# Attention output staging: filling the duplicate high rows of `o_b` from the SP queue, with the SP load order and the output-handoff semaphores reworked

A Trainium2 kernel in raw Bass, reviewed for correctness before it was run.

## The reference

~~~python
import numpy as np
import jax
import jax.numpy as jnp
def _softmax(x, axis=-1):
    return jax.nn.softmax(x, axis=axis)
def _gelu(x):
    return jax.nn.gelu(x, approximate=True)
def _silu(x):
    return jax.nn.silu(x)
def _sigmoid(x):
    return jax.nn.sigmoid(x)
def _layernorm(x, axis=-1, eps=1e-05):
    m = jnp.mean(x, axis=axis, keepdims=True)
    v = jnp.var(x, axis=axis, keepdims=True)
    return (x - m) / jnp.sqrt(v + eps)
def _scatter_add(tgt, idx, src, axis=0):
    return tgt.at[idx].add(src)
def _segment_sum(src, seg, n):
    return jax.ops.segment_sum(src, seg, n)
kernel_name = 'mk_hybrid_d1_jaxref_r8_0aa94e'
def setup_inputs(seed: int=0):
    np.random.seed(seed)
    _w = jnp.asarray
    def _L0_attn_a_setup():
        import jax, jax.numpy as jnp
        import numpy as np
        import math
        DIM = 256
        NH = 16
        Q_RANK = 192
        KV_RANK = 64
        D_NOPE = 128
        D_ROPE = 64
        D_V = 128
        EPS = 1e-06
        B, S = (2, 256)
        THETA = 10000.0
        def _rms_norm(x, w):
            return x * jax.lax.rsqrt(jnp.mean(x * x, axis=-1, keepdims=True) + EPS) * w
        def _rope_cos_sin(seq_len, d):
            inv_freq = 1.0 / THETA ** (jnp.arange(0, d, 2, dtype=jnp.float32) / d)
            t = jnp.arange(seq_len, dtype=jnp.float32)
            freqs = jnp.outer(t, inv_freq)
            return (jnp.cos(freqs), jnp.sin(freqs))
        def _apply_rope(x, cos, sin):
            x1 = x[..., 0::2]
            x2 = x[..., 1::2]
            c = cos[None, :, None, :]
            s = sin[None, :, None, :]
            o1 = x1 * c - x2 * s
            o2 = x1 * s + x2 * c
            return jnp.stack([o1, o2], axis=-1).reshape(x.shape)
        if __name__ == '__main__':
            inp = setup_inputs()
            y = jax.jit(reference)(**inp)
            print(y.shape, y.dtype)
        key = jax.random.key(seed)
        ks = jax.random.split(key, 10)
        sd = 0.02
        return {'x': jax.random.normal(ks[0], (B, S, DIM), dtype=jnp.float32), 'wq_down': jax.random.normal(ks[1], (Q_RANK, DIM), dtype=jnp.float32) * sd, 'wq_up': jax.random.normal(ks[2], (NH * D_NOPE, Q_RANK), dtype=jnp.float32) * sd, 'wq_rope': jax.random.normal(ks[3], (NH * D_ROPE, Q_RANK), dtype=jnp.float32) * sd, 'q_norm_w': jnp.ones((Q_RANK,), dtype=jnp.float32), 'wkv_down': jax.random.normal(ks[4], (KV_RANK, DIM), dtype=jnp.float32) * sd, 'kv_norm_w': jnp.ones((KV_RANK,), dtype=jnp.float32), 'wkv_up': jax.random.normal(ks[5], (NH * (D_NOPE + D_V), KV_RANK), dtype=jnp.float32) * sd, 'wk_rope': jax.random.normal(ks[6], (D_ROPE, DIM), dtype=jnp.float32) * sd, 'wo': jax.random.normal(ks[7], (DIM, NH * D_V), dtype=jnp.float32) * sd}
    _L0_attn_a_in = _L0_attn_a_setup()
    def _L0_attn_b_setup():
        import jax, jax.numpy as jnp
        import numpy as np
        D_MODEL = 256
        N_HEADS = 32
        HEAD_DIM = D_MODEL // N_HEADS
        B, T = (4, 512)
        def _reference_tuple_inner(x, W_in, W_out, log_A, W_dt, b_dt):
            Bsz, Tlen, D = x.shape
            H, hd = log_A.shape
            xp = jnp.einsum('btd,ed->bte', x, W_in)
            dt = jax.nn.softplus(jnp.einsum('btd,hd->bth', xp, W_dt) + b_dt)
            A_cont = -jnp.exp(log_A)
            a = jnp.exp(dt[..., None] * A_cont)
            xh = xp.reshape(Bsz, Tlen, H, hd)
            def combine(c1, c2):
                a1, u1 = c1
                a2, u2 = c2
                return (a1 * a2, a2 * u1 + u2)
            _, ys = jax.lax.associative_scan(combine, (a, xh), axis=1)
            s = ys[:, -1]
            y = jnp.einsum('btd,ed->bte', ys.reshape(Bsz, Tlen, D), W_out)
            return (y, s)
        key = jax.random.key(seed)
        ks = jax.random.split(key, 6)
        return {'x': jax.random.normal(ks[0], (B, T, D_MODEL), dtype=jnp.float32), 'W_in': jax.random.normal(ks[1], (D_MODEL, D_MODEL), dtype=jnp.float32) * (1.0 / np.sqrt(D_MODEL)), 'W_out': jax.random.normal(ks[2], (D_MODEL, D_MODEL), dtype=jnp.float32) * (1.0 / np.sqrt(D_MODEL)), 'log_A': jax.random.normal(ks[3], (N_HEADS, HEAD_DIM), dtype=jnp.float32) * 0.02, 'W_dt': jax.random.normal(ks[4], (N_HEADS, D_MODEL), dtype=jnp.float32) * (1.0 / np.sqrt(D_MODEL)), 'b_dt': jax.random.normal(ks[5], (N_HEADS,), dtype=jnp.float32) * 0.02}
    _L0_attn_b_in = _L0_attn_b_setup()
    def _L0_ffn_setup():
        import jax, jax.numpy as jnp
        import numpy as np
        HIDDEN = 256
        INTER = 688
        LUT_SIZE = 16
        def _ghost_linear(x, idx, lut):
            w = lut[idx]
            return jnp.einsum('bsh,oh->bso', x, w)
        key = jax.random.key(seed)
        k_x, k_lut, k_g, k_u, k_d = jax.random.split(key, 5)
        x = jax.random.normal(k_x, (2, 512, HIDDEN), dtype=jnp.float32)
        lut = jax.random.normal(k_lut, (LUT_SIZE,), dtype=jnp.float32) * 0.02
        gate_idx = jax.random.randint(k_g, (INTER, HIDDEN), 0, LUT_SIZE, dtype=jnp.int32)
        up_idx = jax.random.randint(k_u, (INTER, HIDDEN), 0, LUT_SIZE, dtype=jnp.int32)
        down_idx = jax.random.randint(k_d, (HIDDEN, INTER), 0, LUT_SIZE, dtype=jnp.int32)
        return {'x': x, 'lut': lut, 'gate_idx': gate_idx, 'up_idx': up_idx, 'down_idx': down_idx}
    _L0_ffn_in = _L0_ffn_setup()
    _d = {'L0_attn_a_x': _L0_attn_a_in['x'], 'L0_attn_a_wq_down': _L0_attn_a_in['wq_down'], 'L0_attn_a_wq_up': _L0_attn_a_in['wq_up'], 'L0_attn_a_wq_rope': _L0_attn_a_in['wq_rope'], 'L0_attn_a_q_norm_w': _L0_attn_a_in['q_norm_w'], 'L0_attn_a_wkv_down': _L0_attn_a_in['wkv_down'], 'L0_attn_a_kv_norm_w': _L0_attn_a_in['kv_norm_w'], 'L0_attn_a_wkv_up': _L0_attn_a_in['wkv_up'], 'L0_attn_a_wk_rope': _L0_attn_a_in['wk_rope'], 'L0_attn_a_wo': _L0_attn_a_in['wo'], 'L0_attn_b_W_in': _L0_attn_b_in['W_in'], 'L0_attn_b_W_out': _L0_attn_b_in['W_out'], 'L0_attn_b_log_A': _L0_attn_b_in['log_A'], 'L0_attn_b_W_dt': _L0_attn_b_in['W_dt'], 'L0_attn_b_b_dt': _L0_attn_b_in['b_dt'], 'L0_ffn_lut': _L0_ffn_in['lut'], 'L0_ffn_gate_idx': _L0_ffn_in['gate_idx'], 'L0_ffn_up_idx': _L0_ffn_in['up_idx'], 'L0_ffn_down_idx': _L0_ffn_in['down_idx']}
    _x0 = _d['L0_attn_a_x']
    _d['L0_attn_a_x'] = jax.random.normal(jax.random.fold_in(jax.random.key(seed), 1), (4, 512, 256), dtype=_x0.dtype)
    del _x0
    return _d
def reference(L0_attn_a_x, L0_attn_a_wq_down, L0_attn_a_wq_up, L0_attn_a_wq_rope, L0_attn_a_q_norm_w, L0_attn_a_wkv_down, L0_attn_a_kv_norm_w, L0_attn_a_wkv_up, L0_attn_a_wk_rope, L0_attn_a_wo, L0_attn_b_W_in, L0_attn_b_W_out, L0_attn_b_log_A, L0_attn_b_W_dt, L0_attn_b_b_dt, L0_ffn_lut, L0_ffn_gate_idx, L0_ffn_up_idx, L0_ffn_down_idx):
    def _L0_attn_a_ref(x, wq_down, wq_up, wq_rope, q_norm_w, wkv_down, kv_norm_w, wkv_up, wk_rope, wo):
        import jax, jax.numpy as jnp
        import numpy as np
        import math
        DIM = 256
        NH = 16
        Q_RANK = 192
        KV_RANK = 64
        D_NOPE = 128
        D_ROPE = 64
        D_V = 128
        EPS = 1e-06
        B, S = (2, 256)
        THETA = 10000.0
        def _rms_norm(x, w):
            return x * jax.lax.rsqrt(jnp.mean(x * x, axis=-1, keepdims=True) + EPS) * w
        def _rope_cos_sin(seq_len, d):
            inv_freq = 1.0 / THETA ** (jnp.arange(0, d, 2, dtype=jnp.float32) / d)
            t = jnp.arange(seq_len, dtype=jnp.float32)
            freqs = jnp.outer(t, inv_freq)
            return (jnp.cos(freqs), jnp.sin(freqs))
        def _apply_rope(x, cos, sin):
            x1 = x[..., 0::2]
            x2 = x[..., 1::2]
            c = cos[None, :, None, :]
            s = sin[None, :, None, :]
            o1 = x1 * c - x2 * s
            o2 = x1 * s + x2 * c
            return jnp.stack([o1, o2], axis=-1).reshape(x.shape)
        if __name__ == '__main__':
            inp = setup_inputs()
            y = jax.jit(reference)(**inp)
            print(y.shape, y.dtype)
        bs, seq_len, _ = x.shape
        q_c = _rms_norm(x @ wq_down.T, q_norm_w)
        q_nope = (q_c @ wq_up.T).reshape(bs, seq_len, NH, D_NOPE)
        q_pe = (q_c @ wq_rope.T).reshape(bs, seq_len, NH, D_ROPE)
        kv_c = _rms_norm(x @ wkv_down.T, kv_norm_w)
        kv_up = (kv_c @ wkv_up.T).reshape(bs, seq_len, NH, D_NOPE + D_V)
        k_nope = kv_up[..., :D_NOPE]
        v = kv_up[..., D_NOPE:]
        k_rope_shared = (x @ wk_rope.T).reshape(bs, seq_len, 1, D_ROPE)
        cos, sin = _rope_cos_sin(seq_len, D_ROPE)
        q_pe = _apply_rope(q_pe, cos, sin)
        k_rope_shared = _apply_rope(k_rope_shared, cos, sin)
        k_rope = jnp.broadcast_to(k_rope_shared, (bs, seq_len, NH, D_ROPE))
        q = jnp.concatenate([q_nope, q_pe], axis=-1)
        k = jnp.concatenate([k_nope, k_rope], axis=-1)
        scale = 1.0 / math.sqrt(D_NOPE + D_ROPE)
        scores = jnp.einsum('bqhd,bkhd->bhqk', q, k) * scale
        causal = jnp.tril(jnp.ones((seq_len, seq_len), dtype=bool))
        scores = jnp.where(causal[None, None], scores, -jnp.inf)
        probs = jax.nn.softmax(scores.astype(jnp.float32), axis=-1).astype(q.dtype)
        out = jnp.einsum('bhqk,bkhd->bqhd', probs, v)
        out = out.reshape(bs, seq_len, NH * D_V)
        return out @ wo.T
    def _L0_attn_b_ref(x, W_in, W_out, log_A, W_dt, b_dt):
        import jax, jax.numpy as jnp
        import numpy as np
        D_MODEL = 256
        N_HEADS = 32
        HEAD_DIM = D_MODEL // N_HEADS
        B, T = (4, 512)
        def _reference_tuple_inner(x, W_in, W_out, log_A, W_dt, b_dt):
            Bsz, Tlen, D = x.shape
            H, hd = log_A.shape
            xp = jnp.einsum('btd,ed->bte', x, W_in)
            dt = jax.nn.softplus(jnp.einsum('btd,hd->bth', xp, W_dt) + b_dt)
            A_cont = -jnp.exp(log_A)
            a = jnp.exp(dt[..., None] * A_cont)
            xh = xp.reshape(Bsz, Tlen, H, hd)
            def combine(c1, c2):
                a1, u1 = c1
                a2, u2 = c2
                return (a1 * a2, a2 * u1 + u2)
            _, ys = jax.lax.associative_scan(combine, (a, xh), axis=1)
            s = ys[:, -1]
            y = jnp.einsum('btd,ed->bte', ys.reshape(Bsz, Tlen, D), W_out)
            return (y, s)
        return _reference_tuple_inner(x, W_in, W_out, log_A, W_dt, b_dt)[0]
    def _L0_ffn_ref(x, lut, gate_idx, up_idx, down_idx):
        import jax, jax.numpy as jnp
        import numpy as np
        HIDDEN = 256
        INTER = 688
        LUT_SIZE = 16
        def _ghost_linear(x, idx, lut):
            w = lut[idx]
            return jnp.einsum('bsh,oh->bso', x, w)
        gate = _ghost_linear(x, gate_idx, lut)
        up = _ghost_linear(x, up_idx, lut)
        h = jax.nn.silu(gate) * up
        return _ghost_linear(h, down_idx, lut)
    x = L0_attn_a_x
    x = x + _L0_attn_a_ref(_layernorm(x, axis=-1), L0_attn_a_wq_down, L0_attn_a_wq_up, L0_attn_a_wq_rope, L0_attn_a_q_norm_w, L0_attn_a_wkv_down, L0_attn_a_kv_norm_w, L0_attn_a_wkv_up, L0_attn_a_wk_rope, L0_attn_a_wo)
    x = x + _L0_ffn_ref(_layernorm(x, axis=-1), L0_ffn_lut, L0_ffn_gate_idx, L0_ffn_up_idx, L0_ffn_down_idx)
    x = x + _L0_attn_b_ref(_layernorm(x, axis=-1), L0_attn_b_W_in, L0_attn_b_W_out, L0_attn_b_log_A, L0_attn_b_W_dt, L0_attn_b_b_dt)
    x = x + _L0_ffn_ref(_layernorm(x, axis=-1), L0_ffn_lut, L0_ffn_gate_idx, L0_ffn_up_idx, L0_ffn_down_idx)
    return x
_drawn_inputs = setup_inputs
def setup_inputs(seed=0):
    import zlib
    import numpy as np
    out = dict(_drawn_inputs(seed))
    spreads = {'L0_attn_a_q_norm_w': (1.0, 0.6), 'L0_attn_a_kv_norm_w': (1.0, 0.6)}
    factors = {'L0_attn_a_wq_down': 8.0,
     'L0_attn_a_wq_up': 8.0,
     'L0_attn_a_wq_rope': 8.0,
     'L0_attn_a_wk_rope': 8.0,
     'L0_attn_b_log_A': 8.0,
     'L0_attn_b_b_dt': 8.0}
    for name, (base, spread) in spreads.items():
        noise = np.random.default_rng([zlib.crc32(name.encode()), seed]).standard_normal(out[name].shape)
        drawn = base * np.exp(spread * noise) if base else spread * noise
        out[name] = jnp.asarray(drawn.astype(out[name].dtype))
    for name, factor in factors.items():
        out[name] = (out[name] * factor).astype(out[name].dtype)
    return out
~~~

## The kernel before

This version passed the check below.

Parts that the change does not touch are left out, as marked.

~~~python
import concourse.bass as bass
from concourse import mybir
from contextlib import ExitStack
F32 = mybir.dt.float32
F32R = mybir.dt.float32r
BF16 = mybir.dt.bfloat16
I32 = mybir.dt.int32
ALU = mybir.AluOpType
ACT = mybir.ActivationFunctionType
P = 128
BATCH, SEQ, DIM = 4, 512, 256
TB = SEQ // P
CK = DIM // P
HEADS, NOPE, ROPE, DV = 16, 128, 64, 128
QR, KR = 192, 64
QB = QR - P
DOWN = QR + KR + ROPE
G = 4
UNITS = TB * (HEADS // G)
BLOCKS = (HEADS // G) * TB * (TB + 1) // 2
INTER = 688
FT = INTER // P
TAIL = INTER - FT * P
UP0 = 64
GT = 2 * FT + 1
GW = 2 * FT * P + UP0 + TAIL
LUT = 16
SM_SCALE = float(NOPE + ROPE) ** -0.5
LN_EPS, RMS_EPS = 1e-5, 1e-6
BIG = 1e30
DEPTH = 6
GAPS = 13
LEAD = 8
TOKEN_AT = (0, 2, 3, 8, 10)
NORM_AT = (1, 9)
# ... lines 36 to 54 left out
def ahead(s, b, nb):
    u, m = (s, b + 1) if s < UNITS + 4 else (s - UNITS, BATCH + 1 if nb is None else nb + 1)
    return (u, m) if m <= BATCH else (-1, None)
def token_count(b, k):
    return 1 + 14 * b + k - 4 * (b - (k == 0)) if b else 1 + k
def free_after(e, sem, count):
# ... lines 61 to 73 left out
def build(nc, x_in, wq_down, wq_up, wq_rope, q_norm_w, wkv_down, kv_norm_w, wkv_up, wk_rope, wo,
# ... lines 75 to 77 left out
    with ctx:
# ... lines 79 to 97 left out
        qn_b = keep("qn_b", [P, 1], F32)
        kvn = keep("kvn", [P, KR], F32)
        dt_bias = keep("dt_bias", [P, CK], F32)
        a_neg = keep("a_neg", [P, CK], F32)
# ... lines 102 to 126 left out
        r1 = Arena(nc, r1_at, r1_size)
        wa_hi = r1("wa_hi", [P, HEADS, 2, KR], F32R)
        wa_lo = r1("wa_lo", [P, HEADS, 2, KR], F32R)
        wb_hi = r1("wb_hi", [P, HEADS, 2, KR], F32R)
        wb_lo = r1("wb_lo", [P, HEADS, 2, KR], F32R)
        wqu_at = r1.at
        wo_a = r1("wo_a", [P, HEADS, DIM], F32R)
# ... lines 134 to 153 left out
        kt_lo = r2("kt_lo", [P, 2, SEQ], F32R)
        v_hl = r2("v_hl", [P, 2, TB, 2, KR], F32R)
        prep_at = r2.at
        q_tok = r2("q_tok", [P, 2, G, P], F32)
# ... lines 158 to 163 left out
        pt_lo = r2("pt_lo", [P, 2, G, P], F32R)
        o_a = r2("o_a", [P, 2, G, P], F32R)
        o_b = r2("o_b", [P, 2, G, P], F32R)
        r2f = Arena(nc, r2_at, r2_size)
        st_hi = r2f("st_hi", [P, CK, SEQ], F32R)
# ... lines 169 to 178 left out
        wdt_t = r2f("wdt_t", [P, CK, DIM], F32)
        ssm_nat = nc.alloc_sbuf_tensor_at("ssm_nat", [P, 3, CK, DIM], F32, offset=r2_at)
        r2p = Arena(nc, prep_at, late_at - prep_at)
        dn_nat = r2p("dn_nat", [P, 5, DIM], F32)
        wqr = r2p("wqr", [P, HEADS // 2, QR + QB], F32)
        wkn = r2p("wkn", [P, HEADS, KR], F32)
        wv2 = nc.alloc_sbuf_tensor_at("wv2", [P, HEADS, 2, KR], F32, offset=late_at - 4 * G * SEQ)
        wo_t = nc.alloc_sbuf_tensor_at("wo_t", [P, HEADS, DIM], F32, offset=late_at)
        GC = GT * DIM // 8
        hot = nc.alloc_sbuf_tensor_at("hot", [P, GC], F32, offset=lut_at)
        total = nc.alloc_sbuf_tensor_at("total", [P, GC], F32, offset=lut_at + 4 * GC)
        GU_CHUNKS, DN_CHUNKS = GT * DIM // GC, -(-CK * INTER // GC)
        bank = [nc.alloc_psum_tensor(f"bank{i}", [P, 512], F32) for i in range(8)]
        def sem(name):
            return ctx.enter_context(nc.semaphore(name))
        x_in_s = [sem(f"x_in{b}") for b in range(BATCH)]
        const_in, bias_in, ident_in, tables_in = sem("const_in"), sem("bias_in"), sem("ident_in"), sem("tables_in")
        dnat_in, ssm_in, wkn_in, wv_in, wqr_in, wo_in = (
            sem(n) for n in ("dnat_in", "ssm_in", "wkn_in", "wv_in", "wqr_in", "wo_in"))
        wqu_in = [sem(f"wqu_in{k}") for k in range(2)]
        gu_in, dn_in = sem("gu_in"), sem("dn_in")
        consts = sem("consts")
        pads = sem("pads")
        a_exp, a_ready = sem("a_exp"), sem("a_ready")
        qn_ready = sem("qn_ready")
        qu_dup, qr_dup, v_dup = sem("qu_dup"), sem("qr_dup"), sem("v_dup")
        lut_hot, lut_sum = sem("lut_hot"), sem("lut_sum")
        prep_mm, prep_act, prep_dve = sem("prep_mm"), sem("prep_act"), sem("prep_dve")
        ln_stats, ln_aggr, ln_ref, ln_norm = (
            sem(n) for n in ("ln_stats", "ln_aggr", "ln_ref", "ln_norm"))
        at_bn, at_agg, at_ref = sem("at_bn"), sem("at_agg"), sem("at_ref")
        xt_mm, xt_hi_s, xt_lo_s = sem("xt_mm"), sem("xt_hi_s"), sem("xt_lo_s")
        dp_mm, dp_cp, sq, rms_ref, tok = (
            sem(n) for n in ("dp_mm", "dp_cp", "sq", "rms_ref", "tok"))
        tok_q = sem("tok_q")
        at_mm, at_hi, at_lo = sem("at_mm"), sem("at_hi"), sem("at_lo")
        qa_mm, qa_cp, q_rope = sem("qa_mm"), sem("qa_cp"), sem("q_rope")
        qt_mm, qt_hi_s, qt_lo_s = sem("qt_mm"), sem("qt_hi_s"), sem("qt_lo_s")
        s_mm, s_max, s_exp = sem("s_mm"), sem("s_max"), sem("s_exp")
        recip_s, norm_a, norm_d = sem("recip_s"), sem("norm_a"), sem("norm_d")
        pt_mm, pt_hi_s, pt_lo_s, pv_mm = sem("pt_mm"), sem("pt_hi_s"), sem("pt_lo_s"), sem("pv_mm")
        o_hi_s, o_lo_s, y_mm = sem("o_hi_s"), sem("o_lo_s"), sem("y_mm")
        x_add, f_add, s_add = sem("x_add"), sem("f_add"), sem("s_add")
        gu_mm, silu_s, hf_s, hhi_s, hlo_s, dn_mm = (
            sem(n) for n in ("gu_mm", "silu_s", "hf_s", "hhi_s", "hlo_s", "dn_mm"))
        xp_mm, xp_cp, dt_mm, so_mm = sem("xp_mm"), sem("xp_cp"), sem("dt_mm"), sem("so_mm")
        sp_act, sp_relu, dt_sum, dec_s, scan_s = (
            sem(n) for n in ("sp_act", "sp_relu", "dt_sum", "dec_s", "scan_s"))
        y_hi_s, y_lo_s = sem("y_hi_s"), sem("y_lo_s")
        stored = sem("stored")
        block = ctx.enter_context(nc.Block())
        def t_down(c):
            def pe(e, o):
                for r, rows in ((0, P), (1, P), (2, ROPE)):
                    last = nc.tensor.transpose(o[:, r * P:r * P + rows], dn_nat[0:rows, r, c * P:(c + 1) * P],
                                               ident[0:rows, 0:rows])
                return last
            def act(e, o):
                return nc.scalar.copy(down_hi[:, c, :], o[:, 0:DOWN])
            def dve(e, o):
                return nc.vector.tensor_tensor(down_lo[:, c, :], o[:, 0:DOWN], down_hi[:, c, :], ALU.subtract)
            return pe, act, dve
        def split_scaled(o, hi, lo, s):
            def act(e, b):
                return nc.scalar.activation(hi, o(b), ACT.Copy, scale=s[:, 0:1])
            def dve(e, b):
                return nc.vector.scalar_tensor_tensor(out=lo, in0=o(b), scalar=s[:, 0:1],
                                                      in1=hi, op0=ALU.mult, op1=ALU.subtract)
            return act, dve
        def t_nope(part, k):
            hs = slice(8 * k, 8 * k + 8)
            hi, lo, s = ((wa_hi, wa_lo, qn_a), (wb_hi, wb_lo, qn_b))[part]
            def pe(e, o):
                for j in range(8):
                    last = nc.tensor.matmul(o[:, j * KR:(j + 1) * KR], wqu[:, 8 * k + j, part * P:(part + 1) * P],
                                            wkn[:, 8 * k + j, :], start=True, stop=True)
                return last
# ... lines 256 to 267 left out
        def t_wo_t(k):
# ... lines 269 to 274 left out
            def act(e, o):
                return nc.scalar.copy(wo_t[:, 2 * k, :], o[:, 0:DIM])
            def dve(e, o):
                return nc.vector.tensor_copy(wo_t[:, 2 * k + 1, :], o[:, DIM:2 * DIM])
            return pe, act, dve
        def t_ssm(j):
            def pe(e, o):
                for c in range(CK):
                    for r in range(CK):
                        last = nc.tensor.transpose(o[:, c * DIM + r * P:c * DIM + (r + 1) * P],
                                                   ssm_nat[:, j, r, c * P:(c + 1) * P], ident[:, :])
                return last
            def act(e, o):
                return nc.scalar.copy(ssm_hi[:, j, :, :], o[:, :].rearrange("p (c n) -> p c n", c=CK))
            def dve(e, o):
                return nc.vector.tensor_tensor(ssm_lo[:, j, :, :], o[:, :].rearrange("p (c n) -> p c n", c=CK),
                                               ssm_hi[:, j, :, :], ALU.subtract)
            return pe, act, dve
        def t_wdt():
            def pe(e, o):
                for c in range(CK):
                    for r in range(CK):
                        last = nc.tensor.transpose(o[:, c * DIM + r * P:c * DIM + (r + 1) * P],
                                                   ssm_nat[:, 1, r, c * P:(c + 1) * P], ident[:, :])
                return last
            def act(e, o):
                return nc.scalar.copy(wdt_t[:, 0, :], o[:, 0:DIM])
            def dve(e, o):
                return nc.vector.tensor_copy(wdt_t[:, 1, :], o[:, DIM:2 * DIM])
            return pe, act, dve
        def t_dt_in():
            def pe(e, o):
                for m in range(CK):
                    for c in range(CK):
                        last = nc.tensor.matmul(o[:, m * DIM:(m + 1) * DIM], ssm_nat[:, 0, c, m * P:(m + 1) * P],
                                                wdt_t[:, c, :], start=c == 0, stop=c == CK - 1)
                return last
            _, act, dve = t_ssm(1)
            return pe, act, dve
        def t_vo(k):
# ... lines 315 to 320 left out
            def act(e, o):
                nc.scalar.copy(wo_a[:, 2 * k:2 * k + 2, :], o[:, :].rearrange("p (h n) -> p h n", h=2))
                return nc.scalar.copy(wo_b[KR:P, 2 * k:2 * k + 2, :], o[KR:P, :].rearrange("p (h n) -> p h n", h=2))
            def dve(e, o):
                return nc.vector.tensor_tensor(wo_b[0:KR, 2 * k:2 * k + 2, :],
                                               o[0:KR, :].rearrange("p (h n) -> p h n", h=2),
                                               wo_a[0:KR, 2 * k:2 * k + 2, :], ALU.subtract)
            return pe, act, dve
        def t_gu(c, k):
# ... lines 330 to 337 left out
            def act(e, o):
                return nc.scalar.copy(gu_hi[:, c, c0:c1], o[:, 0:c1 - c0])
            def dve(e, o):
                return nc.vector.tensor_tensor(gu_lo[:, c, c0:c1], o[:, 0:c1 - c0], gu_hi[:, c, c0:c1], ALU.subtract)
            return pe, act, dve
        def t_dn(k):
# ... lines 344 to 352 left out
            def act(e, o):
                if not tail:
                    return nc.scalar.copy(dn_hi[:, 2 * k:2 * k + 2, :], o[:, :].rearrange("p (f n) -> p f n", f=2))
                nc.scalar.copy(dn_hi[:, 2 * k, :], o[:, 0:DIM])
                nc.scalar.copy(dn_hi[0:TAIL, FT, :], o[0:TAIL, DIM:2 * DIM])
                return nc.scalar.copy(dn_hi[UP0:UP0 + TAIL, FT, :], o[0:TAIL, DIM:2 * DIM])
# ... lines 359 to 367 left out
        D_TASKS = [(dnat_in, 80, t_down(c), 6 + c) for c in range(CK)]
        N_TASKS = [((qu_dup, k + 1) if p else (wqu_in[k], 16)) + (t_nope(p, k), (0, 1, 6, 7)[2 * k + p])
                   for k in range(2) for p in range(2)]
        R_TASKS = [(qr_dup, 1, t_rope(p, k), 4 + p) for k in range(2) for p in range(2)]
        Q_TASKS = N_TASKS[0:2] + R_TASKS[0:2] + N_TASKS[2:4] + R_TASKS[2:4]
        W_TASKS = [(wo_in, 16, t_wo_t(k), 4 + k % 4) for k in range(HEADS // 2)]
        V_TASKS = [(v_dup, 1, t_vo(k), 4 + k % 4) for k in range(HEADS // 2)]
        gu_sums = (LUT - 1) * GU_CHUNKS
        dn_sums = (LUT - 1) * DN_CHUNKS
        G_TASKS = [(lut_sum, gu_sums, t_gu(c, k), 2 + 2 * k + c) for k in range(3) for c in range(CK)]
        L_TASKS = [(lut_sum, gu_sums + dn_sums, t_dn(k), 4 + k) for k in range(3)]
        S_TASKS = [(ssm_in, 64, t_wdt(), 7), (ssm_in, 64, t_ssm(0), 2), (ssm_in, 64, t_ssm(2), 3),
                   (ssm_in, 64, t_dt_in(), 2)]
        TASKS = D_TASKS + Q_TASKS + W_TASKS + V_TASKS + G_TASKS + L_TASKS + S_TASKS
# ... lines 382 to 419 left out
        RSQRT = 11
# ... lines 421 to 434 left out
        LN_STEPS = TB + 1 + RSQRT + TB
# ... lines 436 to 447 left out
        REST_TILES = (BATCH - 1) * TB
# ... lines 449 to 505 left out
        def act_xt_part(p, c, o, hi=xt_hi):
            nc.scalar.wait_ge(xt_mm, 2 * p + c + 1)
            nc.scalar.copy(hi[:, c, :], o[:, :]).then_inc(xt_hi_s, 1)
        def dve_xt_part(p, c, o, hi=xt_hi, lo=xt_lo):
            nc.vector.wait_ge(xt_hi_s, 2 * p + c + 1)
# ... lines 511 to 535 left out
        STEPS = 2 * BATCH
        GU = 2 * FT + 1
# ... lines 538 to 554 left out
        primed = {
            "act": [qa_cp, s_exp],
            "dve": [tok, qt_lo_s, o_lo_s, x_add],
            "pe": [at_mm],
        }
        def prime(e, name):
# ... lines 561 to 563 left out
        def _(sp_):
            xr = x_in.rearrange("b (t p) d -> b p t d", p=P)
            outr = out.rearrange("b (t p) d -> b p t d", p=P)
            sp_.dma_start(ident[:, :], c_ident).then_inc(ident_in, 16)
            sp_.dma_start(x[:, 0:TB, :], xr[0]).then_inc(x_in_s[0], 16)
            sp_.dma_start(dn_nat[:, 0, :], wq_down[0:P, :]).then_inc(dnat_in, 16)
            sp_.dma_start(dn_nat[0:QB, 1, :], wq_down[P:QR, :]).then_inc(dnat_in, 16)
            sp_.dma_start(dn_nat[QB:QB + KR, 1, :], wkv_down[:, :]).then_inc(dnat_in, 16)
            wkr = wk_rope.rearrange("(r two) d -> two r d", two=2)
            for two in range(2):
                sp_.dma_start(dn_nat[32 * two:32 * two + 32, 2, :], wkr[two]).then_inc(dnat_in, 16)
            kvu = wkv_up.rearrange("(h two d) r -> two d h r", h=HEADS, two=2)
            sp_.dma_start(wkn[:, :, :], kvu[0]).then_inc(wkn_in, 16)
            qu = wq_up.rearrange("(h d) q -> d h q", h=HEADS)
            sp_.dma_start(wqu[:, 0:8, 0:QR], qu[:, 0:8, :]).then_inc(wqu_in[0], 16)
            sp_.dma_start(x[:, TB:2 * TB, :], xr[1]).then_inc(x_in_s[1], 16)
            qrr = wq_rope.rearrange("(g hh r two) q -> hh two r g q", hh=2, two=2, r=ROPE // 2)
            for hh in range(2):
                for two in range(2):
                    rows = slice(64 * hh + 32 * two, 64 * hh + 32 * two + 32)
                    sp_.dma_start(wqr[rows, :, 0:QR], qrr[hh, two]).then_inc(wqr_in, 16)
            for b in range(2, BATCH):
                sp_.dma_start(x[:, b * TB:(b + 1) * TB, :], xr[b]).then_inc(x_in_s[b], 16)
            sp_.dma_start(cos2[:, :, :], c_cos).then_inc(tables_in, 16)
            sp_.dma_start(sin2[:, :, :], c_sin).then_inc(tables_in, 16)
            sp_.dma_start(mask[:, :], c_mask).then_inc(tables_in, 16)
            sp_.dma_start(wqu[:, 8:16, 0:QR], qu[:, 8:16, :]).then_inc(wqu_in[1], 16)
            sp_.dma_start(wo_nat[:, :, :], wo.rearrange("(c p) d -> p c d", p=P)).then_inc(wo_in, 16)
            sp_.dma_start(wv2[:, :, 0, :], kvu[1]).then_inc(wv_in, 16)
            sp_.wait_ge(tok, token_count(BATCH, 0))
            sp_.wait_ge(at_mm, 1 + 3 * BATCH)
            sp_.dma_start(ssm_nat[:, 0, :, :], w_in.rearrange("(c p) d -> p c d", p=P)).then_inc(ssm_in, 16)
            sp_.dma_start(ssm_nat[:, 2, :, :], w_out.rearrange("(c p) d -> p c d", p=P)).then_inc(ssm_in, 16)
            hpc = P // (DIM // 32)
            for c in range(CK):
                sp_.dma_start(ssm_nat[:, 1, c, :],
                              w_dt[c * hpc:(c + 1) * hpc, :].unsqueeze(1).to_broadcast([hpc, DIM // 32, DIM]))\
                    .then_inc(ssm_in, 16)
            for b in range(BATCH):
                for t in range(TB):
                    sp_.wait_ge(f_add, BATCH * TB + b * TB + t + 1)
                    sp_.dma_start(outr[b, :, t, :], x[:, b * TB + t, :]).then_inc(stored, 16)
            sp_.wait_ge(stored, 16 * BATCH * TB)
        @block.gpsimd
        def _(pool):
            nc.gpsimd.memset(raw_gu[:, GT - 1, :].bitcast(F32), 0.0).then_inc(pads, 1)
            pool.wait_ge(pads, 1)
            pool.wait_ge(wqu_in[0], 16)
            nc.gpsimd.tensor_copy(wqu[:, 0:8, QR:QR + QB], wqu[:, 0:8, P:QR]).then_inc(qu_dup, 1)
            pool.wait_ge(wqr_in, 64)
            nc.gpsimd.tensor_copy(wqr[:, :, QR:QR + QB], wqr[:, :, P:QR]).then_inc(qr_dup, 1)
            pool.wait_ge(wqu_in[1], 16)
            nc.gpsimd.tensor_copy(wqu[:, 8:16, QR:QR + QB], wqu[:, 8:16, P:QR]).then_inc(qu_dup, 1)
            pool.wait_ge(wv_in, 16)
            nc.gpsimd.tensor_copy(wv2[:, :, 1, :], wv2[:, :, 0, :]).then_inc(v_dup, 1)
            pool.wait_ge(wo_in, 16)
            for k, src in enumerate((gate_idx, up_idx)):
                pool.dma_start(raw_gu[:, k:2 * FT:2, :],
                               src[0:FT * P, :].rearrange("(t p) d -> p t d", p=P)).then_inc(gu_in, 16)
                pool.dma_start(raw_gu[k * UP0:k * UP0 + TAIL, GT - 1, :], src[FT * P:INTER, :]).then_inc(gu_in, 16)
            pool.dma_start(raw_dn[:, :, :], down_idx.rearrange("(c p) f -> p c f", p=P)).then_inc(dn_in, 16)
            hpc = P // (DIM // 32)
            for c in range(CK):
                pool.dma_start(dt_bias[:, c:c + 1],
                               b_dt[c * hpc:(c + 1) * hpc].unsqueeze(1).unsqueeze(2).to_broadcast([hpc, DIM // 32, 1]))\
                    .then_inc(bias_in, 16)
            pool.wait_ge(const_in, 16 * 7)
# ... lines 631 to 649 left out
        def _(act):
            prime(act, "act")
            act.dma_start(qn_a[:, :], q_norm_w[0:P].unsqueeze(1)).then_inc(const_in, 16)
            for k in range(2):
                act.dma_start(qn_b[k * QB:(k + 1) * QB, :], q_norm_w[P:QR].unsqueeze(1)).then_inc(const_in, 16)
            act.dma_start(kvn[:, :], kv_norm_w.unsqueeze(0).to_broadcast([P, KR])).then_inc(const_in, 16)
            act.dma_start(lut[:, :], lut_in.unsqueeze(0).to_broadcast([P, LUT])).then_inc(const_in, 16)
            for c in range(CK):
                act.dma_start(a_neg[:, c:c + 1], log_a.rearrange("h (e a) -> (h e) a", a=1)[c * P:(c + 1) * P, :])\
                    .then_inc(const_in, 16)
            act.wait_ge(consts, 1)
            nc.scalar.copy(warm[:, 0:1], one[:, :])
            def down_copy(b, t):
                act.wait_ge(dp_mm, b * TB + t + 1)
                if t == 0:
                    act.wait_ge(at_mm, 1 + 3 * b)
                    act.wait_ge(tok, token_count(b, 0))
                nc.scalar.copy(cd[:, t, :], down_bank(b, t)[:, 0:DOWN]).then_inc(dp_cp, 1)
            def mean_squares(b, t):
                if b:
# ... lines 670 to 672 left out
                tile = cd[:, t, :] if b else down_bank(0, t)
                for k, (c0, c1) in enumerate(((0, QR), (QR, QR + KR))):
                    if t + k:
                        act.wait_ge(sq, (b * TB + t) * 2 + k)
# ... lines 677 to 684 left out
            def feature_high(b, k):
                dst, src, _, _ = feature_major(b, k)
                act.wait_ge(at_mm, 1 + 3 * b + k + 1)
                nc.scalar.copy(dst, src).then_inc(at_hi, 1)
            def exp(b, n, h):
                w = (tile_of(n) + 1) * P
# ... lines 691 to 696 left out
            def q_copy(b, n):
                act.wait_ge(qa_mm, b * UNITS + n + 1)
                free_after(act, qt_mm, b * UNITS + n - 1)
                nc.scalar.copy(q_tok[:, n % 2, :, 0:KR], heads(bank[0])[:, :, 0:KR]).then_inc(qa_cp, 1)
            def qt_high(b, n):
                act.wait_ge(qt_mm, b * UNITS + n + 1)
                free_after(act, s_mm, b * HEADS * TB + G * (n - 1))
                nc.scalar.copy(qt_hi[:, n % 2, :, :].rearrange("p h d -> p (h d)"), bank[1][:, :])\
                    .then_inc(qt_hi_s, 1)
            def normalise(b, n, h):
                if on_dve(n, h):
                    return
                w = (tile_of(n) + 1) * P
                act.wait_ge(recip_s, 2 * (b * UNITS + n) + h // 2 + 1)
                nc.scalar.activation(prob[:, n % 2, h, 0:w], prob[:, n % 2, h, 0:w], ACT.Copy,
                                     scale=rden[:, n % 2, h:h + 1]).then_inc(norm_a, 1)
            def pt_high(b, n, j):
                if j > tile_of(n):
                    return
                c = blocks_before(n) + j
                act.wait_ge(pt_mm, b * BLOCKS + c + 1)
                free_after(act, pv_mm, b * BLOCKS + c - 1)
                nc.scalar.copy(pt_hi[:, c % 2, :, :].rearrange("p h d -> p (h d)"), bank[4 + c % 2][:, :])\
                    .then_inc(pt_hi_s, 1)
            def out_high(b, n):
                act.wait_ge(pv_mm, b * BLOCKS + blocks_before(n + 1))
                free_after(act, y_mm, b * UNITS + n - 1)
                nc.scalar.copy(o_a[:, n % 2, :, :].rearrange("p h d -> p (h d)"), bank[6][:, :])\
                    .then_inc(o_hi_s, 1)
                nc.scalar.copy(o_b[0:KR, n % 2, :, :].rearrange("p h d -> p (h d)"), bank[6][0:KR, :])\
                    .then_inc(o_hi_s, 1)
            def act_slot(s, b, nb):
                def do(step, n, *k):
                    step_of(b, nb, step, n, *k)
                do(normalise, s - 4, 2)
                do(normalise, s - 4, 3)
                do(exp, s - 3, 0)
                do(pt_high, s - 5, 3)
                do(qt_high, s - 2)
                do(exp, s - 3, 1)
                do(pt_high, s - 4, 0)
                do(out_high, s - 5)
                u, m = ahead(s, b, nb)
                if 5 <= u <= 8 and m < BATCH:
                    mean_squares(m, u - 5)
                do(exp, s - 3, 2)
                do(pt_high, s - 4, 1)
                do(exp, s - 3, 3)
                do(q_copy, s)
                u, m = ahead(s, b, nb)
                do(normalise, s - 3, 0)
                if m == BATCH:
                    if u in (14, 15):
                        act_xt_part(m, u - 14, bank[1])
# ... lines 751 to 797 left out
            def high(k, m):
                act.wait_ge(hf_s, (FT + 1) * k + m + 1)
                rows = P if m < FT else TAIL
                nc.scalar.copy(h_hi[0:rows, m, :], h_f[0:rows, m % 2, :]).then_inc(hhi_s, 1)
            def table(func, k):
                act.wait_ge(consts, 1)
# ... lines 804 to 813 left out
            def xp_copy(b):
                free_after(act, scan_s, CK * b)
                for m in range(CK):
                    act.wait_ge(xp_mm, CK * b + m + 1)
                    nc.scalar.copy(xp[:, m, :], bank[4 + m][:, :]).then_inc(xp_cp, 1)
            def y_high(b, m):
                act.wait_ge(scan_s, CK * b + m + 1)
                free_after(act, so_mm, CK * b)
                nc.scalar.copy(y_hi[:, m, :], ys[:, m, :]).then_inc(y_hi_s, 1)
            def softplus(b):
                act.wait_ge(sp_act, 4 * b + 2)
# ... lines 825 to 907 left out
        def _(dve):
# ... lines 909 to 917 left out
            TOKEN_STEPS = 1 + RSQRT + 2 * TB + 4
            def token_step(k, b):
                kr = cd[:, :, QR + KR:DOWN]
                c0 = (RSQRT + 1) * b + 1
                n = k - 1 - RSQRT
# ... lines 923 to 927 left out
                elif n < TB:
                    dve.wait_ge(rms_ref, c0 + RSQRT)
                    nc.vector.tensor_scalar(cd[:, n, 0:QR], cd[:, n, 0:QR], rms_r[:, 2 * n:2 * n + 1], None, ALU.mult)\
                        .then_inc(tok, 1)
                elif n < 2 * TB:
                    t = n - TB
                    dve.wait_ge(rms_ref, c0 + RSQRT)
                    nc.vector.scalar_tensor_tensor(out=cd[:, t, QR:QR + KR], in0=cd[:, t, QR:QR + KR],
                                                   scalar=rms_r[:, 2 * t + 1:2 * t + 2], in1=kvn[:, :],
                                                   op0=ALU.mult, op1=ALU.mult).then_inc(tok, 1)
                elif n < 2 * TB + 2:
                    a = slice(0, half) if n == 2 * TB else slice(half, ROPE)
                    o = slice(half, ROPE) if n == 2 * TB else slice(0, half)
                    nc.vector.tensor_tensor(k_rot[:, :, a], kr[:, :, o], sin2[:, :, a], ALU.mult).then_inc(tok, 1)
                elif n == 2 * TB + 2:
                    dve.wait_ge(tok, token_count(b, 10))
                    nc.vector.tensor_tensor(kr, kr, cos2[:, :, :], ALU.mult).then_inc(tok, 1)
                elif n == 2 * TB + 3:
                    dve.wait_ge(tok, token_count(b, 11))
                    nc.vector.tensor_tensor(kr, kr, k_rot[:, :, :], ALU.add).then_inc(tok, 1)
            def split_values(b):
                kv = cd[:, :, QR:QR + KR]
                nc.vector.tensor_copy(v_hl[:, b % 2, :, 0, :], kv).then_inc(tok, 1)
                dve.wait_ge(tok, token_count(b, 13))
                nc.vector.tensor_tensor(v_hl[:, b % 2, :, 1, :], kv, v_hl[:, b % 2, :, 0, :], ALU.subtract).then_inc(tok, 1)
            def feature_low(b, k):
                dst_hi, src, dst, hi = feature_major(b, k)
# ... lines 955 to 965 left out
            def rope_q(b, n):
                i = tile_of(n)
                q, raw = q_tok[:, n % 2, :, KR:P], heads(bank[0])[:, :, KR:P]
                cs = cos2[:, i:i + 1, :].to_broadcast([P, G, ROPE])
                s0 = sin2[:, i:i + 1, 0:half].to_broadcast([P, G, half])
                s1 = sin2[:, i:i + 1, half:ROPE].to_broadcast([P, G, half])
                k = b * 4 * UNITS + 4 * n
                dve.wait_ge(qa_cp, 1 + b * UNITS + n + 1)
# ... lines 974 to 987 left out
                dve.wait_ge(s_exp, 1 + b * HEADS * TB + G * n + 2 * k + 2)
                if on_dve(n - 2, 2 * k):
                    free_after(dve, norm_d, b * by_dve(UNITS) + by_dve(n - 2, 2 * k + 2))
                else:
                    free_after(dve, norm_a, b * by_act(UNITS) + by_act(n - 2, 2 * k + 2))
                nc.vector.reciprocal(rden[:, n % 2, 2 * k:2 * k + 2], den[:, n % 2, 2 * k:2 * k + 2])\
                    .then_inc(recip_s, 1)
            def normalise(b, n, h):
                if not on_dve(n, h):
                    return
                w = (tile_of(n) + 1) * P
                dve.wait_ge(recip_s, 2 * (b * UNITS + n) + h // 2 + 1)
                nc.vector.tensor_scalar(prob[:, n % 2, h, 0:w], prob[:, n % 2, h, 0:w],
                                        rden[:, n % 2, h:h + 1], None, ALU.mult).then_inc(norm_d, 1)
            def pt_low(b, n, j):
                if j > tile_of(n):
                    return
                c = blocks_before(n) + j
                dve.wait_ge(pt_hi_s, b * BLOCKS + c + 1)
                free_after(dve, pv_mm, b * BLOCKS + c - 1)
                nc.vector.tensor_tensor(pt_lo[:, c % 2, :, :].rearrange("p h d -> p (h d)"), bank[4 + c % 2][:, :],
                                        pt_hi[:, c % 2, :, :].rearrange("p h d -> p (h d)"), ALU.subtract)\
                    .then_inc(pt_lo_s, 1)
            def out_low(b, n):
                dve.wait_ge(o_hi_s, 2 * (b * UNITS + n) + 2)
                nc.vector.tensor_tensor(o_b[KR:P, n % 2, :, :].rearrange("p h d -> p (h d)"), bank[6][0:KR, :],
                                        o_a[0:KR, n % 2, :, :].rearrange("p h d -> p (h d)"), ALU.subtract)\
                    .then_inc(o_lo_s, 1)
            def add_output(b, n):
                if n % (HEADS // G) == HEADS // G - 1:
                    dve.wait_ge(y_mm, b * UNITS + n + 1)
                    dve_x_add(b, tile_of(n), bank[7])
            def dve_slot(s, b, nb, early=(0, 0)):
                def do(step, n, *k):
                    step_of(b, nb, step, n, *k)
                u, m = ahead(s, b, nb)
                def between(k):
                    if m == BATCH:
                        if 4 <= u <= 13 and k in NORM_AT:
                            if u == 4 and k == NORM_AT[0]:
                                dve.wait_ge(x_add, 1 + TB)
                            ln_step(len(NORM_AT) * (u - 4) + NORM_AT.index(k), BATCH, 0)
                        return
                    if 4 <= u <= 7 and m + 1 < BATCH and k == 5:
                        at_norm(m + 1, u - 4)
                    if 8 <= u <= 11 and k in TOKEN_AT:
                        j = len(TOKEN_AT) * (u - 8) + TOKEN_AT.index(k)
                        token_step(j if j <= RSQRT else j + TB, m)
                do(recip, s - 3, 0)
# ... lines 1037 to 1277 left out
        def _(pe):
# ... lines 1279 to 1287 left out
            def to_features(b, k):
                _, o, _, _ = feature_major(b, k)
                c0, c1 = ((0, P), (P, QR), (QR, DOWN))[k]
                for t in range(TB):
                    last = nc.tensor.transpose(o[:, t * P:(t + 1) * P], cd[:, t, c0:c1], ident[:, :])
                last.then_inc(at_mm, 1)
            def q_up(b, n):
                tt = slice(tile_of(n) * P, (tile_of(n) + 1) * P)
# ... lines 1296 to 1334 left out
                    if on_dve(n, G - 1):
                        pe.wait_ge(norm_d, b * by_dve(UNITS) + by_dve(n + 1))
                free_after(pe, pt_lo_s, b * BLOCKS + c - 1)
                for h in range(G):
                    last = nc.tensor.transpose(bank[4 + c % 2][:, h * P:(h + 1) * P],
                                               prob[:, n % 2, h, j * P:(j + 1) * P], ident[:, :])
                last.then_inc(pt_mm, 1)
            def values(b, n, j):
                if j > tile_of(n):
                    return
                c = blocks_before(n) + j
                if j == 0:
                    pe.wait_ge(o_lo_s, 1 + b * UNITS + n)
                if j == 0 and n == 0:
                    pe.wait_ge(tok, token_count(b, 14))
                v = v_hl[:, b % 2, j, :, :].rearrange("p a r -> p (a r)")
                pe.wait_ge(pt_hi_s, b * BLOCKS + c + 1)
                nc.tensor.matmul(bank[6][:, :], v, pt_hi[:, c % 2, :, :].rearrange("p h d -> p (h d)"),
                                 start=j == 0, stop=False)
                pe.wait_ge(pt_lo_s, b * BLOCKS + c + 1)
                nc.tensor.matmul(bank[6][:, :], v, pt_lo[:, c % 2, :, :].rearrange("p h d -> p (h d)"),
                                 start=False, stop=j == tile_of(n)).then_inc(pv_mm, 1)
            def project(b, n):
                g = n % (HEADS // G)
                pe.wait_ge(o_hi_s, 2 * (b * UNITS + n) + 2)
                pe.wait_ge(o_lo_s, 1 + b * UNITS + n + 1)
                if g == 0:
                    pe.wait_ge(x_add, 1 + b * TB + tile_of(n))
                for h in range(G):
                    nc.tensor.matmul(bank[7][:, 0:DIM], o_a[:, n % 2, h, :], wo_a[:, g * G + h, :],
                                     start=g == 0 and h == 0, stop=False)
                    last = nc.tensor.matmul(bank[7][:, 0:DIM], o_b[:, n % 2, h, :], wo_b[:, g * G + h, :],
                                            start=False, stop=g == HEADS // G - 1 and h == G - 1)
                last.then_inc(y_mm, 1)
            def pe_slot(s, b, nb):
                def do(step, n, *k):
                    step_of(b, nb, step, n, *k)
                do(values, s - 5, 0)
                do(p_transpose, s - 5, 3)
                do(scores, s - 3, 1)
                do(values, s - 5, 1)
                u, m = ahead(s, b, nb)
                if m == BATCH:
                    if u in (15, 16):
                        pe.wait_ge(xt_lo_s, 2 * m + u - 14)
                else:
                    if 5 <= u <= 8:
                        pe.wait_ge(dp_cp, m * TB + u - 4)
                    if u in (10, 11) and m + 1 < BATCH:
# ... lines 1384 to 1398 left out
                else:
# ... lines 1400 to 1407 left out
                    if 12 <= u <= 14:
                        if u == 12:
                            pe.wait_ge(tok_q, TB * m)
                            pe.wait_ge(tok, token_count(m, 12))
                        to_features(m, u - 12)
                do(project, s - 6)
# ... lines 1414 to 1424 left out
            pe.wait_ge(dp_cp, TB)
            pe.wait_ge(tok, 1 + TB)
            to_features(0, 0)
            to_features(0, 1)
# ... lines 1429 to 1431 left out
            pe_tasks(pe, *early_tasks(0))
            pe.wait_ge(tok, 1 + 12)
            pe.wait_ge(at_lo, 1)
            to_features(0, 2)
# ... lines 1436 to 1566 left out
_INS = ['L0_attn_a_x', 'L0_attn_a_wq_down', 'L0_attn_a_wq_up', 'L0_attn_a_wq_rope', 'L0_attn_a_q_norm_w',
# ... lines 1568 to 1580 left out
def kernel(**inputs):
# ... lines 1582 to 1588 left out
    for name, value in named:
        a = _np.ascontiguousarray(value)
        arrays[f"in_{name}_dram"] = a
        args.append(nc.dram_tensor(f"in_{name}_dram", a.shape, _mybir.dt.from_np(a.dtype), kind="ExternalInput").ap())
    out = nc.dram_tensor("out_0_dram", (BATCH, SEQ, DIM), F32, kind="ExternalOutput").ap()
# ... lines 1594 to 1597 left out
~~~

## The change

The attention output of each unit is kept as a high part in `o_a` and as a second operand `o_b`, whose lower 64 partitions repeat the high rows. The change takes the second ScalarE copy out of `out_high` and lets an SBUF-to-SBUF DMA on the otherwise idle SP queue make that repeat. `o_hi_s` now counts one per unit, and a new semaphore `o_dup` tells TensorE that the repeated rows have landed. The SSM weight load moves into the SP loop after the first duplicate of the last batch, so that neither stream holds up the other.

~~~diff
--- before.py
+++ after.py
@@ -217,8 +217,9 @@
         s_mm, s_max, s_exp = sem("s_mm"), sem("s_max"), sem("s_exp")
         recip_s, norm_a, norm_d = sem("recip_s"), sem("norm_a"), sem("norm_d")
         pt_mm, pt_hi_s, pt_lo_s, pv_mm = sem("pt_mm"), sem("pt_hi_s"), sem("pt_lo_s"), sem("pv_mm")
         o_hi_s, o_lo_s, y_mm = sem("o_hi_s"), sem("o_lo_s"), sem("y_mm")
+        o_dup = sem("o_dup")
         x_add, f_add, s_add = sem("x_add"), sem("f_add"), sem("s_add")
         gu_mm, silu_s, hf_s, hhi_s, hlo_s, dn_mm = (
             sem(n) for n in ("gu_mm", "silu_s", "hf_s", "hhi_s", "hlo_s", "dn_mm"))
         xp_mm, xp_cp, dt_mm, so_mm = sem("xp_mm"), sem("xp_cp"), sem("dt_mm"), sem("so_mm")
@@ -589,17 +590,26 @@
             sp_.dma_start(mask[:, :], c_mask).then_inc(tables_in, 16)
             sp_.dma_start(wqu[:, 8:16, 0:QR], qu[:, 8:16, :]).then_inc(wqu_in[1], 16)
             sp_.dma_start(wo_nat[:, :, :], wo.rearrange("(c p) d -> p c d", p=P)).then_inc(wo_in, 16)
             sp_.dma_start(wv2[:, :, 0, :], kvu[1]).then_inc(wv_in, 16)
-            sp_.wait_ge(tok, token_count(BATCH, 0))
-            sp_.wait_ge(at_mm, 1 + 3 * BATCH)
-            sp_.dma_start(ssm_nat[:, 0, :, :], w_in.rearrange("(c p) d -> p c d", p=P)).then_inc(ssm_in, 16)
-            sp_.dma_start(ssm_nat[:, 2, :, :], w_out.rearrange("(c p) d -> p c d", p=P)).then_inc(ssm_in, 16)
-            hpc = P // (DIM // 32)
-            for c in range(CK):
-                sp_.dma_start(ssm_nat[:, 1, c, :],
-                              w_dt[c * hpc:(c + 1) * hpc, :].unsqueeze(1).to_broadcast([hpc, DIM // 32, DIM]))\
-                    .then_inc(ssm_in, 16)
+            def load_ssm():
+                sp_.wait_ge(tok, token_count(BATCH, 0))
+                sp_.wait_ge(at_mm, 1 + 3 * BATCH)
+                sp_.dma_start(ssm_nat[:, 0, :, :], w_in.rearrange("(c p) d -> p c d", p=P)).then_inc(ssm_in, 16)
+                sp_.dma_start(ssm_nat[:, 2, :, :], w_out.rearrange("(c p) d -> p c d", p=P)).then_inc(ssm_in, 16)
+                hpc = P // (DIM // 32)
+                for c in range(CK):
+                    sp_.dma_start(ssm_nat[:, 1, c, :],
+                                  w_dt[c * hpc:(c + 1) * hpc, :].unsqueeze(1).to_broadcast([hpc, DIM // 32, DIM]))\
+                        .then_inc(ssm_in, 16)
+            def duplicate(b, n):
+                sp_.wait_ge(o_hi_s, b * UNITS + n + 1)
+                sp_.dma_start(o_b[0:KR, n % 2, :, :].bitcast(F32), o_a[0:KR, n % 2, :, :].bitcast(F32)).then_inc(o_dup, 16)
+            for b in range(BATCH):
+                for n in range(UNITS):
+                    duplicate(b, n)
+                    if b == BATCH - 1 and n == 0:
+                        load_ssm()
             for b in range(BATCH):
                 for t in range(TB):
                     sp_.wait_ge(f_add, BATCH * TB + b * TB + t + 1)
                     sp_.dma_start(outr[b, :, t, :], x[:, b * TB + t, :]).then_inc(stored, 16)
@@ -721,10 +731,8 @@
             def out_high(b, n):
                 act.wait_ge(pv_mm, b * BLOCKS + blocks_before(n + 1))
                 free_after(act, y_mm, b * UNITS + n - 1)
                 nc.scalar.copy(o_a[:, n % 2, :, :].rearrange("p h d -> p (h d)"), bank[6][:, :])\
-                    .then_inc(o_hi_s, 1)
-                nc.scalar.copy(o_b[0:KR, n % 2, :, :].rearrange("p h d -> p (h d)"), bank[6][0:KR, :])\
                     .then_inc(o_hi_s, 1)
             def act_slot(s, b, nb):
                 def do(step, n, *k):
                     step_of(b, nb, step, n, *k)
@@ -1008,9 +1016,9 @@
                 nc.vector.tensor_tensor(pt_lo[:, c % 2, :, :].rearrange("p h d -> p (h d)"), bank[4 + c % 2][:, :],
                                         pt_hi[:, c % 2, :, :].rearrange("p h d -> p (h d)"), ALU.subtract)\
                     .then_inc(pt_lo_s, 1)
             def out_low(b, n):
-                dve.wait_ge(o_hi_s, 2 * (b * UNITS + n) + 2)
+                dve.wait_ge(o_hi_s, b * UNITS + n + 1)
                 nc.vector.tensor_tensor(o_b[KR:P, n % 2, :, :].rearrange("p h d -> p (h d)"), bank[6][0:KR, :],
                                         o_a[0:KR, n % 2, :, :].rearrange("p h d -> p (h d)"), ALU.subtract)\
                     .then_inc(o_lo_s, 1)
             def add_output(b, n):
@@ -1355,9 +1363,10 @@
                 nc.tensor.matmul(bank[6][:, :], v, pt_lo[:, c % 2, :, :].rearrange("p h d -> p (h d)"),
                                  start=False, stop=j == tile_of(n)).then_inc(pv_mm, 1)
             def project(b, n):
                 g = n % (HEADS // G)
-                pe.wait_ge(o_hi_s, 2 * (b * UNITS + n) + 2)
+                pe.wait_ge(o_hi_s, b * UNITS + n + 1)
+                pe.wait_ge(o_dup, 16 * (b * UNITS + n + 1))
                 pe.wait_ge(o_lo_s, 1 + b * UNITS + n + 1)
                 if g == 0:
                     pe.wait_ge(x_add, 1 + b * TB + tile_of(n))
                 for h in range(G):
~~~

## The check

The check is the build for the chip, then a run in the instruction-level simulator with its race detector on. The run must end, and the outputs must be finite and agree with the reference within bounds. The ways it can end:

A. it passes
B. a data race: two accesses to the same memory (SBUF, PSUM or DRAM) that nothing orders, a PSUM bank conflict among them
C. a semaphore race: a wait that different increments can meet, or an increment or clear that is not ordered with a wait and can change what the wait sees
D. deadlock or hang: instructions wait on each other for ever, whether the build finds the cycle, the simulator stops, or the run times out
E. NaN or inf turns up in an output or on the way
F. wrong values: finite, but they differ from the reference by more than the check allows
G. a read of memory that was never written or still holds another tile's data, or an access out of bounds
H. the build refuses the kernel: no space, an operand or instruction that the hardware rules do not allow, or a check of the builder such as low-precision accumulation
I. the chip stops the program with an error

## The review, before the run

**`o_hi_s` counts.** `out_high` now increments once per unit. Its three visible waits (`out_low`, `project`, `duplicate`) all use `b * UNITS + n + 1`. The semaphore is not in `primed`, so no offset of one is needed. Safe unless an omitted line also waits on it.

**`o_a` reuse.** ACT rewrites slot `n % 2` for unit n+2 after `free_after(act, y_mm, ...)`, which asks for n+1 projections. `project(n)` has by then passed `pe.wait_ge(o_dup, 16 * (b * UNITS + n + 1))`. If that wait really means DMA n has finished, the DMA's read of `o_a` is over.

**`o_b` reuse.** DMA n is issued after `o_hi_s` reaches n+1. ACT reaches that only after y_mm n-1, so `project(n-2)` has finished reading the slot. DVE writes partitions `KR:P` and the DMA writes `0:KR`, so they do not overlap.

**Bank 6.** `values` waits for `o_lo_s`, which follows `o_hi_s`. One ACT reader fewer removes nothing that was needed.

**SP order and deadlock.** `load_ssm` waits for tok 45 (`token_count(4, 0)` = 1+56-12) and at_mm 13.
- `values(3, 0, 0)` already waits for `token_count(3, 14)` = 45, and it precedes `o_hi_s` 49, on which `duplicate(3, 0)` waits.
- The key features of batch 3 come from `to_features(3, 2)`, which gives at_mm 13, and the scores need them first.
- So `load_ssm` cannot block `duplicate(3, 1)`. The output stores follow every duplicate and need the second FFN.

**Dtype and values.** Both sides are bitcast to F32, so the HWDGE copy does not cast. The bytes are the already rounded F32R values, so the numerics match the old copy. A builder rule about who produces an F32R matmul operand is a small risk.

**`o_dup`, the place that deserves least trust.** All 64 DMAs increment one semaphore by 16, and PE waits at every intermediate multiple. This is sound only if DMA n has completed before DMA n+1 can increment. SP never waits on `o_dup`; it waits only on `o_hi_s`. Take b=0, n=0:
- ACT finishes `out_high(0)`, `o_hi_s` = 1, and SP issues DMA 0.
- DVE runs `out_low(0)`, which needs `o_hi_s` but not `o_dup`.
- Unit 1 has only j=0, assuming tile 0 covers the first four units. In its slot, PE runs `do(values, s - 5, 0)` before `do(project, s - 6)`. So pv_mm for unit 1 rises before PE reaches the wait for `o_dup` 16.
- `out_high(1)` needs pv_mm 2 and y_mm 0, so `o_hi_s` becomes 2 and SP issues DMA 1.

Nothing in this chain requires DMA 0 to have finished. Both DMAs can be in flight, and PE's wait for 16 can be met by a mixture of their increments, for example 8 and 8. The same holds for later neighbours: y_mm n, taken by `out_high(n+1)`, proves only that DMA n-1 is done.

The Trainium skill's "DMA: Bandwidth & Descriptors" page says that engines finish independently, that completion is not FIFO per issuing engine, and that each in-flight slot needs its own semaphore. The rest of the kernel follows this. `x_in_s` and `wqu_in` have one semaphore per transfer, and the other visible groups (`dnat_in` 80, `wqr_in` 64, `const_in` 16*7, `ssm_in` 64, `stored`) are waited on only at their full total. `o_dup` breaks the pattern.

In time, a slot is probably longer than one small DMA, so values may well be right in a plain run. A detector that reasons by ordering should still report the wait. Two semaphores by `n % 2` would close it: DMA n+2 is issued only after y_mm shows `project(n)` has passed its wait. The remaining doubt is whether the detector treats DMAs on one queue as completing in order.

Chances: A 20%, B 7%, C 62%, D 3%, E 1%, F 1%, G 1%, H 4%, I 1%.

Forecast: C.

## The result

The version failed with a semaphore race.

~~~text
SemaphoreRace: SP (I-171) increments semaphore 169:o_dup from 16 to 32 and is not ordered after PE (I-8627)'s wait for it >= 16, which can be met by SP (I-169) (incremented it to 16) and also by this update: on hardware the wait may pass after either.
~~~

## The repair

A later version passed the same check. Against the failing version:

~~~diff
--- before.py
+++ after.py
@@ -212,19 +212,19 @@
             sem(n) for n in ("dp_mm", "dp_cp", "sq", "rms_ref", "tok"))
         tok_q = sem("tok_q")
         at_mm, at_hi, at_lo = sem("at_mm"), sem("at_hi"), sem("at_lo")
         qa_mm, qa_cp, q_rope = sem("qa_mm"), sem("qa_cp"), sem("q_rope")
         qt_mm, qt_hi_s, qt_lo_s = sem("qt_mm"), sem("qt_hi_s"), sem("qt_lo_s")
         s_mm, s_max, s_exp = sem("s_mm"), sem("s_max"), sem("s_exp")
         recip_s, norm_a, norm_d = sem("recip_s"), sem("norm_a"), sem("norm_d")
         pt_mm, pt_hi_s, pt_lo_s, pv_mm = sem("pt_mm"), sem("pt_hi_s"), sem("pt_lo_s"), sem("pv_mm")
         o_hi_s, o_lo_s, y_mm = sem("o_hi_s"), sem("o_lo_s"), sem("y_mm")
-        o_dup = sem("o_dup")
+        o_dup = [sem(f"o_dup{k}") for k in range(2)]
         x_add, f_add, s_add = sem("x_add"), sem("f_add"), sem("s_add")
         gu_mm, silu_s, hf_s, hhi_s, hlo_s, dn_mm = (
             sem(n) for n in ("gu_mm", "silu_s", "hf_s", "hhi_s", "hlo_s", "dn_mm"))
         xp_mm, xp_cp, dt_mm, so_mm = sem("xp_mm"), sem("xp_cp"), sem("dt_mm"), sem("so_mm")
         sp_act, sp_relu, dt_sum, dec_s, scan_s = (
             sem(n) for n in ("sp_act", "sp_relu", "dt_sum", "dec_s", "scan_s"))
         y_hi_s, y_lo_s = sem("y_hi_s"), sem("y_lo_s")
         stored = sem("stored")
         block = ctx.enter_context(nc.Block())
@@ -597,19 +597,19 @@
                 sp_.dma_start(ssm_nat[:, 0, :, :], w_in.rearrange("(c p) d -> p c d", p=P)).then_inc(ssm_in, 16)
                 sp_.dma_start(ssm_nat[:, 2, :, :], w_out.rearrange("(c p) d -> p c d", p=P)).then_inc(ssm_in, 16)
                 hpc = P // (DIM // 32)
                 for c in range(CK):
                     sp_.dma_start(ssm_nat[:, 1, c, :],
                                   w_dt[c * hpc:(c + 1) * hpc, :].unsqueeze(1).to_broadcast([hpc, DIM // 32, DIM]))\
                         .then_inc(ssm_in, 16)
             def duplicate(b, n):
                 sp_.wait_ge(o_hi_s, b * UNITS + n + 1)
-                sp_.dma_start(o_b[0:KR, n % 2, :, :].bitcast(F32), o_a[0:KR, n % 2, :, :].bitcast(F32)).then_inc(o_dup, 16)
+                sp_.dma_start(o_b[0:KR, n % 2, :, :].bitcast(F32), o_a[0:KR, n % 2, :, :].bitcast(F32)).then_inc(o_dup[n % 2], 16)
             for b in range(BATCH):
                 for n in range(UNITS):
                     duplicate(b, n)
                     if b == BATCH - 1 and n == 0:
                         load_ssm()
             for b in range(BATCH):
                 for t in range(TB):
                     sp_.wait_ge(f_add, BATCH * TB + b * TB + t + 1)
                     sp_.dma_start(outr[b, :, t, :], x[:, b * TB + t, :]).then_inc(stored, 16)
@@ -1359,19 +1359,19 @@
                 pe.wait_ge(pt_hi_s, b * BLOCKS + c + 1)
                 nc.tensor.matmul(bank[6][:, :], v, pt_hi[:, c % 2, :, :].rearrange("p h d -> p (h d)"),
                                  start=j == 0, stop=False)
                 pe.wait_ge(pt_lo_s, b * BLOCKS + c + 1)
                 nc.tensor.matmul(bank[6][:, :], v, pt_lo[:, c % 2, :, :].rearrange("p h d -> p (h d)"),
                                  start=False, stop=j == tile_of(n)).then_inc(pv_mm, 1)
             def project(b, n):
                 g = n % (HEADS // G)
                 pe.wait_ge(o_hi_s, b * UNITS + n + 1)
-                pe.wait_ge(o_dup, 16 * (b * UNITS + n + 1))
+                pe.wait_ge(o_dup[n % 2], 16 * ((b * UNITS + n) // 2 + 1))
                 pe.wait_ge(o_lo_s, 1 + b * UNITS + n + 1)
                 if g == 0:
                     pe.wait_ge(x_add, 1 + b * TB + tile_of(n))
                 for h in range(G):
                     nc.tensor.matmul(bank[7][:, 0:DIM], o_a[:, n % 2, h, :], wo_a[:, g * G + h, :],
                                      start=g == 0 and h == 0, stop=False)
                     last = nc.tensor.matmul(bank[7][:, 0:DIM], o_b[:, n % 2, h, :], wo_b[:, g * G + h, :],
                                             start=False, stop=g == HEADS // G - 1 and h == G - 1)
                 last.then_inc(y_mm, 1)
~~~

## Why

**The fault.** The change puts 64 DMAs, 4 batches of 16 units, on one semaphore:

`sp_.dma_start(o_b[0:KR, n % 2, :, :].bitcast(F32), o_a[0:KR, n % 2, :, :].bitcast(F32)).then_inc(o_dup, 16)`

TensorE waits at each intermediate multiple:

`pe.wait_ge(o_dup, 16 * (b * UNITS + n + 1))`

Such a wait identifies one DMA only if that DMA has completed before the next one can increment. For units 0 and 1 nothing enforces that. In `duplicate` SP waits only on `o_hi_s`, which says the source rows are ready.

**From the code to the message.** A wait for 16 is `project(0, 0)`, since 16 * (0 + 0 + 1) = 16. No other trip waits for that value. The step from 0 to 16 belongs to the DMA of unit 0 and the step from 16 to 32 to the DMA of unit 1.

1. `out_high(0, 0)` raises `o_hi_s` to 1, and SP issues the first DMA.
2. DVE runs `out_low(0, 0)`, which needs `o_hi_s` but not `o_dup`.
3. In `pe_slot`, `do(values, s - 5, 0)` stands before `do(project, s - 6)`. PE therefore starts the values of unit 1 before the wait of unit 0. If unit 1 belongs to tile 0, it has only j = 0, and `pv_mm` can rise before that wait.
4. `out_high(0, 1)` asks for that `pv_mm` count and for `free_after(act, y_mm, b * UNITS + n - 1)`, which is 0 here. `o_hi_s` becomes 2, and SP issues the second DMA.

No edge leads from PE's wait for 16 to the second increment. That is the report: the update to 32 "is not ordered after" the wait, which "can be met by SP (I-169)" and "also by this update". Issue from one queue in program order did not satisfy the detector.

**The repair.** All its changed lines belong to the fix. `o_dup` becomes two semaphores. The DMA increments `o_dup[n % 2]`, and `project` waits on the same one for `16 * ((b * UNITS + n) // 2 + 1)`. `UNITS` is 4 * 4 = 16, which is even, so `n % 2` is also the parity of the running unit number. Units 0, 2, 4 give 16, 32, 48 on the first semaphore; units 1, 3, 5 give the same on the second.

Consecutive DMAs no longer share a counter. The next DMA on the same counter, that of unit n+2, needs the `o_hi_s` of `out_high` n+2. That copy waits for a `y_mm` count of n+1, and so for `project` of unit n, which comes after its `o_dup` wait. The chain wait, matmul, `y_mm`, ACT copy, `o_hi_s`, SP issue orders each increment after the previous wait on its counter. This cures the fault and does not merely silence the check, because each wait can now be met only by its own DMA.

The repair leaves the move of `load_ssm`, the halved `o_hi_s` counts, the F32 bitcasts and the removed ACT copy as they were, and that version passed. None of them had to be undone to cure the fault.

**Not settled.** The bodies of `tile_of` and `free_after` and part of `pe_slot` are left out, so it is not shown which later neighbouring units race too. The run reports one pair, and does not show whether any value came out wrong.

## On a chip

It can do harm on a chip. The Trainium skill's "DMA: Bandwidth & Descriptors" page says that a DMA's engines finish independently, each adding one to the semaphore, and it reports stale data on trn2 when two DMAs in flight shared one; here PE could read rows of `o_b[0:KR]` that have not landed, and ACT could then rewrite `o_a` under a DMA still reading it. Nothing shown tells how often the two DMAs would really overlap in this kernel.

## The review in hindsight

The review forecast C and named the semaphore, the wait and the pair of DMAs that the tool reported. The deciding step was to ask what the issuing engine waits for: "SP never waits on `o_dup`; it waits only on `o_hi_s`." It then traced units 0 and 1 with real counts and found that "Nothing in this chain requires DMA 0 to have finished."

Its doubt, "whether the detector treats DMAs on one queue as completing in order", is answered by the message: the two SP increments were not taken as ordering the wait. The fix it sketched, "Two semaphores by `n % 2`", is the one that passed, with the same argument through `y_mm`. Its remark that a slot is "probably longer than one small DMA" remains untested by the runs. The trace rested on tile 0 covering the first four units, which it marked as an assumption.

## What to carry to other kernels

When a copy moves from a compute engine to a DMA queue, do not carry over a running count on one semaphore unchecked. Ask for each intermediate wait whether the next DMA on that semaphore can be issued before the earlier one has completed; if so, give each buffer slot its own semaphore or make the issuing engine wait for the earlier DMA first. Then check that reuse of the slot runs through the consumer that waited, so that the next increment on that semaphore is ordered behind the wait.
